# A change to a kernel

A Trainium2 kernel in raw Bass. Each change is traced through the code before it is run; then its result is given, and at the end why.

## The inputs

The reference program's inputs, by name, type and shape:

~~~text
x: float32 [8, 256, 512]
ctx_2048: float32 [8, 256, 512]
mask_BxS2_bk0: bool [8, 256]
L0_attn_q_weight: float32 [512, 512]
L0_attn_k_weight: float32 [512, 512]
L0_attn_v_weight: float32 [512, 512]
L0_attn_o_weight: float32 [512, 512]
L0_attn_q_bias: float32 [512]
L0_attn_k_bias: float32 [512]
L0_attn_v_bias: float32 [512]
L0_attn_o_bias: float32 [512]
L0_ffn_Wg: float32 [1408, 512]
L0_ffn_Wu: float32 [1408, 512]
L0_ffn_Wd: float32 [512, 1408]
L0_ffn_Wr: float32 [8, 512]
L0_ffn_Ag: float32 [8, 16, 512]
L0_ffn_Bg: float32 [8, 1408, 16]
L0_ffn_Au: float32 [8, 16, 512]
L0_ffn_Bu: float32 [8, 1408, 16]
L0_ffn_Ad: float32 [8, 16, 1408]
L0_ffn_Bd: float32 [8, 512, 16]
L1_attn_Wq: float32 [512, 512]
L1_attn_bq: float32 [512]
L1_attn_Wk: float32 [512, 512]
L1_attn_bk: float32 [512]
L1_attn_Wv: float32 [512, 512]
L1_attn_bv: float32 [512]
L1_attn_Wo: float32 [512, 512]
L1_attn_bo: float32 [512]
L1_xattn_ssm_kernel: float32 [32, 512]
L1_xattn_D: float32 [32]
L1_ffn_w1: float32 [2048, 512]
L1_ffn_b1: float32 [2048]
L1_ffn_ln_g: float32 [2048]
L1_ffn_ln_b: float32 [2048]
L1_ffn_w2: float32 [512, 2048]
L1_ffn_b2: float32 [512]
~~~

## The kernel

This version passes the check below. Parts that the changes do not touch are left out, as marked.

~~~python
from contextlib import ExitStack
import numpy as np
import concourse.bass as bass
from concourse import mybir
F32 = mybir.dt.float32
F32R = mybir.dt.float32r
BF16 = mybir.dt.bfloat16
ALU = mybir.AluOpType
ACT = mybir.ActivationFunctionType
AX = mybir.AxisListType
P = 128
B, T, D = 8, 256, 512
N = B * T
KT = D // P
CHUNK = 64
NC = N // CHUNK
# ... lines 17 to 22 left out
GROUPS1, HD1 = 8, 64
DFF, FT = 1408, 11
E_, R_ = 8, 16
INNER, IT = 2048, 16
SH, SD = 32, 8
TB = T // P
class Chain:
    def __init__(self, engine, sem, i=None, per=0):
        self.engine, self.sem, self.i, self.per, self.n = engine, sem, i, per, 0
    def step(self, instruction):
        instruction.then_inc(self.sem, 1)
        self.n += 1
        self.engine.wait_ge(self.sem, self.n if self.i is None else self.i * self.per + self.n)
    def close(self):
        assert self.i is None or self.n == self.per, (self.n, self.per)
class Maker:
    def __init__(self, nc, ctx):
        self.nc, self.ctx = nc, ctx
    def sb(self, name, shape, dt=F32, side="left"):
        return self.ctx.enter_context(self.nc.sbuf_tensor(name, shape, dt, side=side))
    def at(self, offset, name, shape, dt=F32):
        return self.nc.alloc_sbuf_tensor_at(name, shape, dt, offset=offset)
    def ps(self, name, shape, dt=F32):
        return self.ctx.enter_context(self.nc.psum_tensor(name, shape, dt))
# ... lines 47 to 57 left out
        mk = Maker(nc, ctx)
# ... lines 59 to 67 left out
        ones = mk.sb("a0_ones", [NC, P])
# ... lines 69 to 88 left out
        s_ = {n: sem(f"a0_{n}") for n in names}
# ... lines 90 to 311 left out
def attention0_core(nc, io, sem, keep):
    HALF = HEADS0 // 2
    SLOTS = HALF // 2
    NS = 2 * B
    RING = 3
# ... lines 317 to 322 left out
    ring_at, turn_at = {}, {}
# ... lines 324 to 345 left out
        mk = Maker(nc, ctx)
# ... lines 347 to 350 left out
        qs = [mk.sb(f"a1_qs{n}", [P, 2 * SLOTS, T], F32R) for n in range(2)]
        ks, vv = keep["ks"], keep["vv"]
        prob = mk.sb("a1_prob", [P, 4, 2, TB, T])
        rowmax = mk.sb("a1_rowmax", [P, 2, TB, HALF])
        negmax = mk.sb("a1_negmax", [HALF, 2, T], F32R)
        av = mk.sb("a1_av", [P, 2, HEADS0 // 4, T])
        rinv = mk.sb("a1_rinv", [P, 2, HALF])
        ctxt = mk.sb("a1_ctxt", [P, D])
        ring = [mk.ps(f"a1_ring{n}", [P, 512]) for n in range(RING)]
        sT = [mk.ps(f"a1_sT{n}", [P, 2, TB, T]) for n in range(2)]
        pav = mk.ps("a1_pav", [P, 2, T])
        ring_done, ring_read = sem("a1_ring_done"), sem("a1_ring_read")
# ... lines 363 to 365 left out
        sT_done, exp_done, av_done = sem("a1_sT_done"), sem("a1_exp_done"), sem("a1_av_done")
# ... lines 367 to 512 left out
                def claim(n):
                    if n >= RING:
                        pe.wait_ge(ring_read, n - RING + 1)
                    return ring[n % RING]
# ... lines 517 to 632 left out
    dst = staged_piece(raw, n)
# ... lines 634 to 636 left out
        src, dst = io["AuT" if a else "AgT"].rearrange("(k p) e -> p k e", p=P), dst.rearrange("p (k e) -> p k e", e=E_ * R_)
    else:
        src = io["AdT"].rearrange("(f p) e -> p f e", p=P)[:, AD_CUT[c][0]:AD_CUT[c][1], :]
        dst = dst.rearrange("p (f e) -> p f e", e=E_ * R_)
    sp.dma_start(dst, src).then_inc(landed, 16)
def attention0_finish(nc, io, sem, keep):
    NT = N // P
    RING, RR = 4, 8
# ... lines 645 to 647 left out
    rows = (Maker(nc, first).sb("x_first", [P, EARLY * TB, D], side="right"),
            fix.sb("x_rows1", [P, NT - EARLY * TB, D], side="right"))
# ... lines 650 to 654 left out
    with ExitStack() as ctx:
        mk = Maker(nc, ctx)
# ... lines 657 to 675 left out
        ones = mk.sb("a2_ones", [P, P])
# ... lines 677 to 690 left out
        s_ = {n: sem(f"a2_{n}") for n in names}
# ... lines 692 to 699 left out
        with nc.Block() as block:
# ... lines 701 to 760 left out
                dve.tensor_scalar(pdiag[:, :], keep["ident"][0:NC, 0:NC], peak[:, :], None, ALU.mult).then_inc(s_["pdiag_ready"], 1)
# ... lines 762 to 785 left out
                ch.step(dve.tensor_tensor(tdiag[:, :], tinv[0:NC, :], keep["ident"][0:NC, 0:NC], ALU.mult))
# ... lines 787 to 828 left out
            def _(act):
# ... lines 830 to 851 left out
                for i in range(B + 2):
                    if i + 2 < B:
                        rounded(i + 2)
                    for q in range(TB):
                        n = (i - 2) * TB + q
                        if 0 <= n < NT:
                            act.wait_ge(s_["root_ready"], n + 1)
                            act.activation(row_of(rows, n), row_of(rows, n), ACT.Identity, bias=stats[:, n, 8:9],
                                           scale=stats[:, n, 9:10])
# ... lines 861 to 897 left out
        mk = Maker(nc, ctx)
# ... lines 899 to 912 left out
def constants(nc, ctx):
    mk = Maker(nc, ctx)
    keep = dict(ident=mk.sb("ident", [P, P]), identb=mk.sb("identb", [P, P], BF16),
                neghalf=mk.sb("neghalf", [P, 1]))
    made = ctx.enter_context(nc.semaphore("identity_made"))
# ... lines 918 to 934 left out
def cross_attention(nc, io, sem, keep):
    NT = N // P
    HALF = HALF_FF
    rows, ct, cf, mask8, raw = (keep["rows1"][n] for n in ("rows", "ct", "cf", "mask8", "raw"))
# ... lines 939 to 955 left out
    with keep["rows1"]["held"], ExitStack() as ctx:
        mk = Maker(nc, ctx)
# ... lines 958 to 966 left out
        prob = gap[:, 2 * KT * P:2 * KT * P + 2 * T].rearrange("p (u t) -> p u t", u=2)
        probT = gap[:, 2 * KT * P + 2 * T:2 * KT * P + 4 * T].rearrange("p (u b t) -> p u b t", u=2, b=TB)
# ... lines 969 to 978 left out
        s_ = {n: sem(f"c_{n}") for n in names}
# ... lines 980 to 989 left out
        with nc.Block() as block:
# ... lines 991 to 1064 left out
            def _(act):
                for s in range(NT + 6):
# ... lines 1067 to 1074 left out
                    if 0 <= n < NT:
# ... lines 1076 to 1078 left out
                        act.activation(prob[:, n % 2, :], score[:, n % 2, :], ACT.Exp, bias=negmax[:, n:n + 1],
                                       accum_out=rowsum[:, n:n + 1]).then_inc(s_["exp_done"], 1)
# ... lines 1081 to 1147 left out
def attention1_front(mk, start):
    big = KT * D * 4
    return dict(w=[mk.at(start + h * 4 * big, f"d_w{h}", [P, 4, KT, D], F32R) for h in range(2)],
                high=mk.at(start + 8 * big, "d_high", [P, 2, 2, KT, T], F32R),
                xh=mk.at(start + 10 * big, "d_xh", [P, KT, T], F32R),
                xl=mk.at(start + 10 * big + big // 2, "d_xl", [P, KT, T], F32R),
                staging=[mk.at(start + (11 + n) * big, f"d_staging{n}", [P, KT, D]) for n in range(2)])
def expert_feedforward(nc, io, sem, keep):
    ER = E_ * R_
    SCALING = 2.0
    NS = B * FT
# ... lines 1159 to 1164 left out
    for step in range(-1, B + 1):
# ... lines 1166 to 1175 left out
    with own["rows"], own["held"], ExitStack() as ctx:
        mk = Maker(nc, ctx)
# ... lines 1178 to 1187 left out
        pick = mk.sb("f_pick", [P, 2, T])
        weigh = mk.sb("f_weigh", [P, 2, 2, T])
# ... lines 1190 to 1210 left out
        s_ = {n: sem(f"f_{n}") for n in names}
# ... lines 1212 to 1217 left out
        with nc.Block() as block:
# ... lines 1219 to 1263 left out
            def _(pe):
                def claim(item, b):
                    n = MISC[item, b]
                    if n >= 1:
                        pe.wait_ge(s_["misc_read"], n)
# ... lines 1269 to 1329 left out
                def down(t):
# ... lines 1331 to 1341 left out
                    if n < NS:
# ... lines 1343 to 1346 left out
                        for q in range(TB):
                            cols = slice(q * P, (q + 1) * P)
# ... lines 1349 to 1352 left out
                def turn_next(q):
# ... lines 1354 to 1356 left out
                    dst = gu[(NS - 3 + q) % 3][:, :, :].rearrange("p w t -> p (w t)")
# ... lines 1358 to 1369 left out
                for t in range(1, NS + 3):
                    b, s = t // FT, t % FT
                    ahead, tail = b + 1 < B, 1 <= b <= B
# ... lines 1373 to 1398 left out
            def _(act):
# ... lines 1400 to 1416 left out
                def fetch_masks(b, q):
# ... lines 1418 to 1420 left out
                    cols = slice(q * P, (q + 1) * P)
# ... lines 1422 to 1465 left out
                for t in range(NS + 3):
                    b, s = t // FT, t % FT
                    ahead, tail = b + 1 < B, 1 <= b < B
# ... lines 1469 to 1510 left out
            def _(dve):
# ... lines 1512 to 1555 left out
                def low_product(b):
                    dve.wait_ge(s_["a_done"], b + 1)
                    dve.wait_ge(s_["masks_ready"], (b + 1) * 2 * TB)
                    for j in range(2):
                        dve.tensor_tensor(raw_low[:, j, :, :], misc[:, :].rearrange("p (w t) -> p w t", w=2),
                                          pick[:, j, :].unsqueeze(1).broadcast_to([P, 2, T]), ALU.mult).then_inc(s_["low_ready"], 1)
# ... lines 1562 to 1580 left out
                def expand_low(e):
                    dve.wait_ge(s_["bg_high"], e + 1)
                    dve.tensor_tensor(bg[:, e % BR, 1, :, :], entry[:, e % 2, 0:2 * P].rearrange("p (w c) -> p w c", w=2),
                                      bg[:, e % BR, 0, :, :], ALU.subtract).then_inc(s_["bg_ready"], 1)
# ... lines 1585 to 1591 left out
                def take_one(b):
# ... lines 1593 to 1595 left out
                    dve.tensor_tensor(tw[:, 0, :], pt[0][:, 0:T], weigh[:, b % 2, 0, :], ALU.mult).then_inc(s_["one_read"], 1)
                def take_two(b):
                    dve.wait_ge(s_["taken"], (b + 1) * FT + 2)
                    dve.tensor_tensor(tw[:, 1, :], pt[1][:, 0:T], weigh[:, b % 2, 1, :], ALU.mult).then_inc(s_["two_read"], 1)
# ... lines 1600 to 1610 left out
                def normal(b):
                    for q in range(TB):
                        x = xt[:, b % XT, q, :]
                        dve.wait_ge(s_["root_ready"], b * TB + q + 1)
                        dve.tensor_scalar(x, x, stats[:, q, 6:7], stats[:, q, 9:10], ALU.subtract, ALU.mult
                                          ).then_inc(s_["x_ready"], 1)
                    dve.wait_ge(s_["x_ready"], (b + 1) * TB)
# ... lines 1618 to 1629 left out
                for t in range(NS + 3):
                    b, s = t // FT, t % FT
                    ahead, tail = b + 1 < B, b >= 1
# ... lines 1633 to 1655 left out
                    if tail and t < NS and s == 8:
                        normal(b - 1)
# ... lines 1658 to 1661 left out
                    if tail and t < NS and s == 3:
                        take_two(b - 1)
                    if tail and t < NS and s in (5, 6):
# ... lines 1665 to 1668 left out
                for q in range(TB):
                    dve.wait_ge(s_["nx_high"], q + 1)
                    src = gu[(NS - 3 + q) % 3][:, :, :].rearrange("p w t -> p (w t)").rearrange("p (k t) -> p k t", k=KT)
                    dve.tensor_tensor(nxl[:, :, q * P:(q + 1) * P], src, nxh[:, :, q * P:(q + 1) * P], ALU.subtract
                                      ).then_inc(s_["nx_low"], 1)
                for q in range(TB):
                    take_back(B - 1, q)
                normal(B - 1)
STAGES.append(expert_feedforward)
# ... lines 1678 to 1684 stand in the diff
    SUMMED = {(0, 0): 0, (0, 1): 1, (0, 2): 2, (1, 0): 3, (1, 1): 4, (1, 2): 5, (2, 0): 6, (2, 1): 7}
    MEANS_IN, SCALE_IN = 3, 3
    held = ExitStack()
    fix = Maker(nc, held)
    wmean, winv = fix.sb("g_wmean", [P, 2], side="right"), fix.sb("g_winv", [P, 2], side="right")
    front = keep["front1"]
# ... lines 1691 to 1698 stand in the diff
        return step + (0 if item[0] == "o" else 2 if item[0] == "x" else 1)
    ring_at = {}
    for step in STEPS:
        for item in ITEMS:
            if real(owner(step, item)) and (item[0] != "x" or owner(step, item)):
                ring_at[item, owner(step, item)] = len(ring_at)
    with ExitStack() as ctx:
        mk = Maker(nc, ctx)
        mk.sb("d_front", [P, FRONT // 4])
        beta = mk.sb("d_beta", [P, 2, KT])
        vrow = mk.sb("d_vrow", [P, D])
        orow = mk.sb("d_orow", [P, D])
# ... lines 1711 to 1724 stand in the diff
        wq = mk.sb("d_wq", [P, 2, INNER], BF16)
        offset = mk.sb("d_offset", [P, 2])
# ... lines 1727 to 1736 stand in the diff
        got_x = [sem(f"d_got_x{u}") for u in range(XT)]
        got_w = [sem(f"d_got_w{u}") for u in range(2)]
        sent_w = [sem(f"d_sent_w{u}") for u in range(2)]
        stored = sem("d_stored")
        wraw = [piece[:, :, :].rearrange("p k o -> p (k o)") for piece in staging]
        with nc.Block() as block:
            @block.sync
            def _(sp):
# ... lines 1745 to 1747 left out
                def load_piece(m):
                    if m < 2:
                        sp.wait_ge(s_["w_split"], m + 1)
                    elif m < PIECES + 2:
# ... lines 1752 to 1766 left out
                sp.dma_start(beta[:, :, :], io["b1qk"]).then_inc(s_["beta_in"], 16)
                load_x(1)
                sp.dma_start(vrow[:, :], io["b1v"].broadcast_to([P, D])).then_inc(s_["rows_in"], 16)
                sp.dma_start(orow[:, :], io["bo1"].broadcast_to([P, D])).then_inc(s_["rows_in"], 16)
# ... lines 1771 to 1795 left out
            def _(pool):
                pool.wait_ge(s_["rows_in"], 32)
                for step in STEPS:
# ... lines 1799 to 1802 left out
                    if real(b):
                        if b:
                            pool.wait_ge(s_["ring_read"], ring_at["x1", b] + 1)
                        else:
                            pool.wait_ge(got_x[0], 16)
                        for q in range(TB):
                            pool.tensor_tensor(xt[:, b, q, :], xt[:, b, q, :], orow[:, :], ALU.add
                                               ).then_inc(s_["orow_added"], 1)
                    b = step
                    if real(b):
                        for q in range(TB):
                            n = b * TB + q
                            pool.wait_ge(s_["var_ready"], n + 1)
# ... lines 1816 to 1821 left out
            def _(pe):
                def claim(item, b):
                    n = ring_at[item, b]
                    if n >= RING:
                        pe.wait_ge(s_["ring_read"], n - RING + 1)
                    return ring[n % RING]
                def turn_x(b, q):
                    dst = claim(f"x{q}", b)
                    pe.wait_ge(got_x[b % XT], 16 * (b // XT + 1))
                    for k in range(KT):
                        last = pe.transpose(dst[:, k * P:(k + 1) * P], xt[:, b, q, k * P:(k + 1) * P], keep["ident"][:, :])
                    last.then_inc(s_["ring_done"], 1)
                def project(b, wi, half):
                    dst = claim("qk"[wi] + str(half), b)
                    if half == 0 and wi == 0 and b:
                        pe.wait_ge(s_["ring_read"], ring_at["x1", b] + 1)
                    for f in range(2):
                        o, m = half * 2 + f, 0
                        for k in range(KT):
                            for hw, xs in ((0, xh), (1, xh), (0, xl)):
                                last = pe.matmul(dst[:, f * T:(f + 1) * T], w[hw][:, wi, k, o * P:(o + 1) * P], xs[:, k, :],
                                                 start=(m == 0), stop=(m == 3 * KT - 1))
                                m += 1
                    last.then_inc(s_["ring_done"], 1)
                def project_v(b, q):
                    dst, m = claim(f"v{q}", b), 0
                    pe.wait_ge(s_["w_split"], 1)
                    for k in range(KT):
                        for hw, xs in ((0, xh), (1, xh), (0, xl)):
                            last = pe.matmul(dst[:, :], xs[:, k, q * P:(q + 1) * P], w[hw][:, 2, k, :],
                                             start=(m == 0), stop=(m == 3 * KT - 1))
                            m += 1
                    last.then_inc(s_["ring_done"], 1)
# ... lines 1855 to 1900 stand in the diff
                    pe.wait_ge(s_["fl_done"], (b + 1) * PR)
                    pe.wait_ge(s_["w_split"], 2)
                    for k in range(KT):
                        for fs, hw in ((fh, 0), (fh, 1), (fl, 0)):
                            last = pe.matmul(dst[:, :], fs[:, k, q * P:(q + 1) * P], w[hw][:, 3, k, :],
# ... lines 1906 to 1925 stand in the diff
                        project_v(step + 1, 0)
                    if now:
                        values(step, PR - 1)
                    if nxt:
                        project_v(step + 1, 1)
                        scores(step + 1, 0)
                        scores(step + 1, 1)
                    if now:
# ... lines 1934 to 1947 stand in the diff
                    act.activation(w[0][:, n, :, :], staging[n % 2][:, :, :], ACT.Copy).then_inc(s_["w_high"], 1)
                def high_part(b, wi, half):
                    n = ring_at["qk"[wi] + str(half), b]
                    act.wait_ge(s_["ring_done"], n + 1)
                    for f in range(2):
# ... lines 1953 to 1961 stand in the diff
                        act.wait_ge(got_w[c % 2], 16 * (c // 2 + 1))
                        if c >= 2:
                            act.wait_ge(s_["wsum_ready"], c - 1)
                        act.activation(wq[:, c % 2, :], wraw[c % 2], ACT.Abs, accum_out=wsum[:, c:c + 1]
                                       ).then_inc(s_["wsum_ready"], 1)
                def scale_piece(c):
                    act.wait_ge(s_["winv_ready"], 2)
                    act.wait_ge(got_w[c % 2], 16 * (PIECES // 2 + c // 2 + 1))
                    act.activation(wraw[c % 2], wraw[c % 2], ACT.Identity, scale=winv[:, c // KT:c // KT + 1],
                                   bias=offset[:, 0:1]).then_inc(s_["w_scaled"], 1)
                def take_offset(c):
                    act.wait_ge(s_["w_clamped"], c + 1)
                    if c >= 2:
# ... lines 1975 to 1981 stand in the diff
                    if step == -1:
                        act.wait_ge(s_["beta_in"], 16)
                    for pr in range(PR):
                        if nxt:
                            high_part(step + 1, pr // 2, pr % 2)
# ... lines 1987 to 2017 stand in the diff
            @block.vector
            def _(dve):
                def split(n):
                    dve.wait_ge(s_["w_high"], n - 1)
                    dve.tensor_tensor(w[1][:, n, :, :], staging[n % 2][:, :, :], w[0][:, n, :, :], ALU.subtract
                                      ).then_inc(s_["w_split"], 1)
                def low_part(b, wi, half):
                    n = ring_at["qk"[wi] + str(half), b]
                    dve.wait_ge(s_["high_done"], b * 2 * KT + wi * KT + half * 2 + 2)
                    for f in range(2):
                        o = half * 2 + f
# ... lines 2029 to 2050 stand in the diff
                    dve.tensor_tensor(v[:, b % 2, q, :], ring[n % RING][:, :], vrow[:, :], ALU.add).then_inc(s_["ring_read"], 1)
                def residual(b, q):
                    n, x = ring_at[f"o{q}", b], xt[:, b, q, :]
                    dve.wait_ge(s_["ring_done"], n + 1)
                    dve.wait_ge(s_["orow_added"], b * TB + q + 1)
                    dve.tensor_tensor(x, ring[n % RING][:, :], x, ALU.add).then_inc(s_["ring_read"], 1)
                    dve.wait_ge(s_["ring_read"], n + 1)
                    tail.step(dve.bn_stats(stats[:, b, q, 0:6], x))
                    dve.bn_aggr(stats[:, b, q, 6:8], stats[:, b, q, 0:6]).then_inc(s_["var_ready"], 1)
                def normal(b, q):
                    x = xt[:, b, q, :]
                    dve.wait_ge(s_["root_ready"], b * TB + q + 1)
                    dve.tensor_scalar(x, x, stats[:, b, q, 6:7], stats[:, b, q, 1:2], ALU.subtract, ALU.mult
                                      ).then_inc(s_["x_ready"], 1)
                def means():
                    dve.wait_ge(s_["wall_ready"], 1)
                    for n in range(2):
                        mean = wmean[:, n:n + 1]
                        wm.step(dve.tensor_reduce(mean, wall[:, n * KT:(n + 1) * KT], AX.X, ALU.add))
                        wm.step(dve.tensor_scalar(mean, mean, 1.0 / (D * INNER), 1e-5, ALU.mult, ALU.max))
                        dve.reciprocal(winv[:, n:n + 1], mean).then_inc(s_["winv_ready"], 1)
                def clamp(c):
# ... lines 2073 to 2087 stand in the diff
                    if step == -1:
                        dve.wait_ge(s_["beta_in"], 16)
                    if real(step - 1):
                        normal(step - 1, 1)
                    for pr in range(PR):
                        if nxt:
# ... lines 2094 to 2121 stand in the diff
                    if SCALE_IN <= step < SCALE_IN + KT:
                        clamp(2 * (step - SCALE_IN))
                    if now:
# ... lines 2125 to 2145 stand in the diff
    return ap.rearrange("(b h i) f -> h b i f", b=B, i=2 * SD)[n]
def long_convolution(nc, io, sem, keep):
    NT = N // P
    FAR = SD // 2 - 1
    WIDE = SD + SD // 2
    BS = B * SD
    HALF = SD // 2
    COLS = HALF * SD + HALF
    YS = B * COLS
    RING = 4
    CR, QR, ZR = 3, 3, 2
    own_rows = Maker(nc, keep["ternary"]["held"]).sb("x_rows", [P, NT, D])
    keep["ternary"]["rows"] = rows = own_rows
    with ExitStack() as ctx:
        mk = Maker(nc, ctx)
# ... lines 2161 to 2169 left out
        py = [mk.ps(f"e_py{n}", [P, 512]) for n in range(RING)]
        pc = [mk.ps(f"e_pc{n}", [P, 512]) for n in range(2)]
# ... lines 2172 to 2175 left out
        s_ = {n: sem(f"e_{n}") for n in names}
# ... lines 2177 to 2194 left out
        with nc.Block() as block:
# ... lines 2196 to 2249 left out
            def _(act):
                def queries(n):
# ... lines 2252 to 2255 left out
                    dst = qx[:, n % QR, :, :, :, :].rearrange("p k b h w -> p (k b h) w")
                    act.activation(dst[:, :, 0:SD], src, ACT.Copy).then_inc(s_["q_ready"], 1)
                    act.activation(dst[:, :, SD:WIDE], src[:, :, 0:WIDE - SD], ACT.Copy).then_inc(s_["q_ready"], 1)
                def widen(n):
# ... lines 2260 to 2265 left out
                    dst = cx[:, n % CR, :, :, :, :].rearrange("p k b h w -> p (k b) h w")
                    act.activation(dst[:, :, :, 0:SD], src, ACT.Copy).then_inc(s_["c_wide"], 1)
                    act.activation(dst[:, :, :, SD:WIDE], src[:, :, :, 0:WIDE - SD], ACT.Copy).then_inc(s_["c_wide"], 1)
                def put(h):
# ... lines 2270 to 2272 left out
                    act.activation(pc[h % 2][:, 0:KT * BS].rearrange("p (n i) -> p n i", i=SD), every(h, 0, 1, SD)[:, :, 0, :],
                                   ACT.Copy).then_inc(s_["c_ready"], 1)
                def wraps(h):
                    act.wait_ge(s_["z_ready"], (h + 1) * KT)
                    for d in range(1, FAR + 1):
                        plane = planes[:, h % 2, :, HALF + d, :, :]
                        act.activation(plane[:, :, :, 0:d], plane[:, :, :, SD:SD + d], ACT.Copy).then_inc(s_["z_wrapped"], 1)
                def square(n):
                    act.wait_ge(s_["mean_ready"], n + 1)
                    act.activation(junk[:, n % 2, :], rows[:, n, :], ACT.Square, bias=stats[:, n, 1:2],
                                   accum_out=stats[:, n, 2:3]).then_inc(s_["square_ready"], 1)
                def normal(n):
                    act.wait_ge(s_["root_ready"], n + 1)
                    act.activation(rows[:, n, :], rows[:, n, :], ACT.Identity, bias=stats[:, n, 5:6], scale=stats[:, n, 4:5])
# ... lines 2287 to 2347 left out
            def _(dve):
# ... lines 2349 to 2360 left out
                def weigh(h):
                    u, n = h % 2, h // 2
                    if h % 2 == 0:
                        dve.wait_ge(s_["q_ready"], 2 * n + 2)
                    if h >= 2:
                        dve.wait_ge(s_["z_added"], h - 1)
                    for t in range(KT):
                        i = h * KT + t
                        dve.wait_ge(s_["y_done"], i + 1)
                        ys = py[i % RING][:, 0:YS].rearrange("p (b c) -> p b c", c=COLS)
                        y = ys[:, :, 0:HALF * SD].rearrange("p b (d i) -> p b d i", i=SD)
                        dve.tensor_tensor(own(u, t), y, query(t, h, 0, 1, HALF, SD), ALU.mult)
                        dve.tensor_tensor(opposite(u, t), ys[:, :, HALF * SD:COLS].unsqueeze(2).broadcast_to([P, B, 2, HALF]),
                                          query(t, h, HALF, HALF, 2, HALF), ALU.mult)
                        dve.tensor_tensor(moved(u, t), y[:, :, 1:1 + FAR, :], query(t, h, 0, 0, FAR, SD), ALU.mult
                                          ).then_inc(s_["z_ready"], 1)
# ... lines 2377 to 2393 left out
def ternary_feedforward(nc, io, sem, keep):
# ... lines 2395 to 2414 left out
    with own["held"], ExitStack() as ctx:
        mk = Maker(nc, ctx)
# ... lines 2417 to 2424 left out
        shift = mk.sb("g_shift", [P, INNER])
# ... lines 2426 to 2459 left out
        s_ = {n: sem(f"g_{n}") for n in names}
# ... lines 2461 to 2463 left out
        with nc.Block() as block:
# ... lines 2465 to 2513 left out
            def _(act):
# ... lines 2515 to 2524 left out
                for s in STEPS:
# ... lines 2526 to 2542 left out
                    if t is not None:
                        act.wait_ge(s_["mean_ready"], t + 1)
                        act.activation(junk[:, 0, :], ha[:, t % 3, :], ACT.Square, bias=hs[:, t, 1:2],
                                       accum_out=hs[:, t, 2:3]).then_inc(s_["var1"], 1)
                    t = tile_at(s, 0)
                    if t is not None:
# ... lines 2549 to 2551 left out
                        act.activation(q1f[:, t % 2, :, :], pq1[:, :].rearrange("p (k t) -> p k t", k=KT), ACT.Identity,
                                       bias=minus[:, :]).then_inc(s_["turn_read"], 1)
# ... lines 2554 to 2568 left out
            def _(pe):
                def claim(item):
                    n = turn_at[item]
                    if n >= 1:
                        pe.wait_ge(s_["turn_read"], n)
# ... lines 2574 to 2632 left out
            def _(dve):
# ... lines 2634 to 2637 left out
                def group_scales(g):
# ... lines 2639 to 2650 left out
                    high = lhigh[:, of].bitcast(F32)
# ... lines 2652 to 2664 left out
                dve.tensor_tensor(takes[:, 0:1], keep["ident"][0:4, 1:2], keep["ident"][0:4, 3:4], ALU.add).then_inc(s_["consts"], 1)
# ... lines 2666 to 2772 left out
        keep = constants(nc, ctx)
# ... lines 2774 to 2795 left out
~~~

## The check

Each version is built for the chip and then run in the instruction-level simulator with its race detector on. The run must end, and the outputs must be finite and agree with the reference within bounds. A version can fail by a data race, a semaphore race, a deadlock, NaN or inf, wrong values, a read of memory that it has not written, or a refusal by the build. The simulator fills memory that was never written with NaN and refuses most reads of bytes that still belong to an earlier tile. The race detector takes semaphore waits and drains, with what follows from them, as order. Queue order serves between TensorE's matmuls and transposes, except in the row-tile case below; on another engine it does not order a compute instruction's write after an earlier compute instruction's read, whatever the distance. It also counts as data races, when nothing orders them, two engines on one PSUM bank and 32-partition quadrant, reads included; two matmuls from different row tiles of one tiling mode into one bank and quadrant; and two Pool instructions in which different Q7 cores both read or both write the same 16 partitions, the cores being counted from each operand's start partition. A wait on an engine's compute instruction covers its earlier compute instructions. Most reads of SBUF or PSUM bytes last written under another tensor's name are refused, padding included.

## Change 1, to the kernel above

~~~diff
--- before.py
+++ after.py
@@ -1678,7 +1678,8 @@
 def attention1(nc, io, sem, keep):
     G = GROUPS1
     PR = G // 2
-    RING = 4
+    RING = 3
+    SETS = 2
     XT = 4
     STEPS = range(-2, B)
     PIECES = 2 * KT
@@ -1691,8 +1692,7 @@
     w, high, xh, xl, staging = (front[n] for n in ("w", "high", "xh", "xl", "staging"))
     keep["ternary"] = dict(held=held, wmean=wmean, winv=winv)
     SCALE = G ** -0.5
-    ITEMS = ("q0", "q1", "k0", "k1", "v0", "v1", "s00", "s01", "s10", "s11", "o0", "s20", "s21", "s30", "s31", "x0", "x1",
-             "o1", "max")
+    ITEMS = ("q0", "q1", "k0", "k1", "v0", "v1", "o0", "x0", "x1", "o1")
     def real(b):
         return 0 <= b < B
     def owner(step, item):
@@ -1711,14 +1711,12 @@
         xt = mk.sb("d_x", [P, B, TB, D])
         low = mk.sb("d_low", [P, 2, 2, KT, T], F32R)
         v = mk.sb("d_v", [P, 2, TB, D])
-        ones = mk.sb("d_ones", [P, HD1])
-        which = mk.sb("d_which", [P, PR])
-        pick = mk.sb("d_pick", [P, PR, P], F32R)
-        nmax = mk.sb("d_nmax", [P, TB, P])
-        nmaxT = mk.sb("d_nmaxT", [P, T], F32R)
-        prob = mk.sb("d_prob", [P, 4, 2, TB, T])
-        rinv = mk.sb("d_rinv", [P, 2, T])
-        feat = mk.sb("d_feat", [P, PR, T])
+        nmax = mk.sb("d_nmax", [P, PR, 2, TB])
+        shift = mk.sb("d_shift", [P, PR, 2, TB])
+        total = mk.sb("d_total", [P, PR, 2, TB])
+        rinv = mk.sb("d_rinv", [P, PR, 2, TB])
+        prob = mk.sb("d_prob", [P, PR, 2, TB, T])
+        probT = mk.sb("d_probT", [P, 2, 2, TB, T])
         fh = mk.sb("d_fh", [P, PR, T], F32R)
         fl = mk.sb("d_fl", [P, PR, T], F32R)
         stats = mk.sb("d_stats", [P, B, TB, 8])
@@ -1727,10 +1725,11 @@
         wsum = mk.sb("d_wsum", [P, PIECES])
         wall = mk.sb("d_wall", [P, PIECES])
         ring = [mk.ps(f"d_ring{n}", [P, 512]) for n in range(RING)]
-        st = mk.ps("d_st", [P, 2, TB, T])
-        pav = [mk.ps(f"d_pav{n}", [P, 2, T]) for n in range(2)]
-        names = ("rows_in", "beta_in", "w_high", "w_split", "made", "ring_done", "ring_read", "xh_done", "high_done", "sT_done", "exp_done",
-                 "av_done", "av_steps", "feat_done", "fh_done", "fl_done", "orow_added", "tail_steps", "var_ready",
+        square = [[mk.ps(f"d_square{u}{e}", [P, TB, T]) for e in range(2)] for u in range(SETS)]
+        pav = mk.ps("d_pav", [P, T])
+        names = ("rows_in", "beta_in", "w_high", "w_split", "made", "ring_done", "ring_read", "xh_done", "high_done", "scores_done",
+                 "max_done", "shift_done", "exp_done", "rinv_done", "prob_ready", "turned_done", "even_done", "odd_done",
+                 "av_done", "fh_done", "fl_done", "orow_added", "tail_steps", "var_ready",
                  "eps_added", "root_ready", "x_ready", "wsum_ready", "wall_ready", "wmean_steps", "winv_ready", "w_scaled",
                  "w_clamped", "w_ready")
         s_ = {n: sem(f"d_{n}") for n in names}
@@ -1855,46 +1854,48 @@
                 def scores(b, pr):
                     if pr == 0:
                         pe.wait_ge(s_["ring_read"], ring_at["k1", b] + 1)
-                    dst = [claim(f"s{pr}{e}", b) for e in range(2)]
+                    n = b * PR + pr
+                    if pr >= SETS:
+                        pe.wait_ge(s_["exp_done"], 2 * TB * (n - SETS + 1))
+                    elif b:
+                        pe.wait_ge(s_["even_done"], (b - 1) * PR + PR - SETS + pr + 1)
+                        pe.wait_ge(s_["odd_done"], (b - 1) * PR + PR - SETS + pr + 1)
+                    dst = square[pr % SETS]
                     for q in range(TB):
                         cols = slice(q * P, (q + 1) * P)
                         for m, (qs, ks) in enumerate(((high, high), (high, low), (low, high))):
                             for e in range(2):
                                 rows = slice(e * HD1, (e + 1) * HD1)
-                                last = pe.matmul(dst[e][:, q * T:(q + 1) * T], qs[rows, b % 2, 0, pr, cols],
+                                last = pe.matmul(dst[e][:, q, :], qs[rows, b % 2, 0, pr, cols],
                                                  ks[rows, b % 2, 1, pr, :], start=(m == 0), stop=(m == 2))
                                 if q == TB - 1 and m == 2:
-                                    last.then_inc(s_["ring_done"], 1)
-                def turned_scores(b, pr):
-                    if pr == 0:
-                        pe.wait_ge(s_["ring_read"], ring_at["max", b] + 1)
+                                    last.then_inc(s_["scores_done"], 1)
+                def turn_probabilities(b, pr):
                     n = b * PR + pr
-                    if n >= 1:
-                        pe.wait_ge(s_["exp_done"], n)
-                    for t in range(TB):
-                        cols = slice(t * P, (t + 1) * P)
-                        for m, (ks, qs) in enumerate(((high, high), (low, high), (high, low))):
-                            for e in range(2):
-                                rows = slice(e * HD1, (e + 1) * HD1)
-                                pe.matmul(st[:, e, t, :], ks[rows, b % 2, 1, pr, cols], qs[rows, b % 2, 0, pr, :],
-                                          start=(m == 0), stop=False)
-                        for e in range(2):
-                            rows = slice(e * HD1, (e + 1) * HD1)
-                            last = pe.matmul(st[:, e, t, :], pick[rows, pr, :], nmaxT[rows, :], start=False, stop=True)
-                    last.then_inc(s_["sT_done"], 1)
+                    if pr < SETS:
+                        pe.wait_ge(s_["exp_done"], 2 * TB * (b * PR + PR - SETS + pr + 1))
+                    else:
+                        pe.wait_ge(s_["even_done"], n - SETS + 1)
+                        pe.wait_ge(s_["odd_done"], n - SETS + 1)
+                    pe.wait_ge(s_["prob_ready"], n + 1)
+                    for e in range(2):
+                        for t in range(TB):
+                            for q in range(TB):
+                                last = pe.transpose(square[pr % SETS][e][:, t, q * P:(q + 1) * P],
+                                                    prob[:, pr, e, q, t * P:(t + 1) * P], keep["ident"][:, :])
+                        last.then_inc(s_["turned_done"], 1)
                 def values(b, j):
                     n = b * PR + j
-                    pe.wait_ge(s_["exp_done"], n + 1)
-                    if n >= 2:
-                        pe.wait_ge(s_["feat_done"], n - 1)
+                    pe.wait_ge(s_["even_done"], n + 1)
+                    pe.wait_ge(s_["odd_done"], n + 1)
+                    if n:
+                        pe.wait_ge(s_["fl_done"], n)
                     for t in range(TB):
                         for e in range(2):
                             g = 2 * j + e
-                            pe.matmul(pav[n % 2][e * HD1:(e + 1) * HD1, 0, :], v[:, b % 2, t, g * HD1:(g + 1) * HD1],
-                                      prob[:, n % 4, e, t, :], start=(t == 0), stop=(t == TB - 1), skip_group_check=True)
-                        for e in range(2):
-                            last = pe.matmul(pav[n % 2][e * HD1:(e + 1) * HD1, 1, :], ones[:, :], prob[:, n % 4, e, t, :],
-                                             start=False, stop=(t == TB - 1), skip_group_check=True)
+                            last = pe.matmul(pav[e * HD1:(e + 1) * HD1, :], v[:, b % 2, t, g * HD1:(g + 1) * HD1],
+                                             probT[:, n % 2, e, t, :], start=(t == 0), stop=(t == TB - 1),
+                                             skip_group_check=True)
                     last.then_inc(s_["av_done"], 1)
                 def outputs(b, q):
                     dst, m = claim(f"o{q}", b), 0
@@ -1906,20 +1907,14 @@
                                              start=(m == 0), stop=(m == 3 * KT - 1))
                             m += 1
                     last.then_inc(s_["ring_done"], 1)
-                def turn_max(b):
-                    dst = claim("max", b)
-                    pe.wait_ge(s_["ring_read"], ring_at["s31", b] + 1)
-                    for q in range(TB):
-                        last = pe.transpose(dst[:, q * P:(q + 1) * P], nmax[:, q, :], keep["ident"][:, :])
-                    last.then_inc(s_["ring_done"], 1)
-                pe.wait_ge(s_["made"], 6)
+                pe.wait_ge(s_["made"], 2)
                 for step in STEPS:
                     now, nxt, far = real(step), real(step + 1), real(step + 2)
                     for pr in range(PR):
                         if nxt:
                             project(step + 1, pr // 2, pr % 2)
                         if now:
-                            turned_scores(step, pr)
+                            turn_probabilities(step, pr)
                             if pr >= 1:
                                 values(step, pr - 1)
                     if nxt:
@@ -1934,14 +1929,13 @@
                         outputs(step, 0)
                     if nxt:
                         scores(step + 1, 2)
-                        scores(step + 1, 3)
                     if far and step + 2:
                         turn_x(step + 2, 0)
                         turn_x(step + 2, 1)
+                    if nxt:
+                        scores(step + 1, 3)
                     if now:
                         outputs(step, 1)
-                    if nxt:
-                        turn_max(step + 1)
             @block.scalar
             def _(act):
                 def split(n):
@@ -1953,9 +1947,23 @@
                         o = half * 2 + f
                         act.activation(high[:, b % 2, wi, o, :], ring[n % RING][:, f * T:(f + 1) * T], ACT.Identity,
                                        bias=beta[:, wi, o:o + 1]).then_inc(s_["high_done"], 1)
+                def exponentials(b, pr):
+                    n = b * PR + pr
+                    act.wait_ge(s_["shift_done"], n + 1)
+                    for e in range(2):
+                        for q in range(TB):
+                            act.activation(prob[:, pr, e, q, :], square[pr % SETS][e][:, q, :], ACT.Exp, scale=SCALE,
+                                           bias=shift[:, pr, e, q:q + 1], accum_out=total[:, pr, e, q:q + 1]
+                                           ).then_inc(s_["exp_done"], 1)
+                def fetch_even(b, pr):
+                    n = b * PR + pr
+                    act.wait_ge(s_["turned_done"], 2 * n + 1)
+                    act.activation(probT[:, n % 2, 0, :, :], square[pr % SETS][0][:, :, :], ACT.Copy
+                                   ).then_inc(s_["even_done"], 1)
                 def feature_high(b, j):
-                    act.wait_ge(s_["feat_done"], b * PR + j + 1)
-                    act.activation(fh[:, j, :], feat[:, j, :], ACT.Copy).then_inc(s_["fh_done"], 1)
+                    n = b * PR + j
+                    act.wait_ge(s_["av_done"], n + 1)
+                    act.activation(fh[:, j, :], pav[:, :], ACT.Copy).then_inc(s_["fh_done"], 1)
                 def magnitudes(step, place):
                     if (step, place) in SUMMED:
                         c = SUMMED[step, place]
@@ -1975,7 +1983,7 @@
                         act.wait_ge(sent_w[c % 2], 16 * (c // 2))
                     act.activation(wq[:, c % 2, :], wraw[c % 2], ACT.Identity, bias=offset[:, 1:2]
                                    ).then_inc(s_["w_ready"], 1)
-                act.wait_ge(s_["made"], 6)
+                act.wait_ge(s_["made"], 2)
                 split(2)
                 for step in STEPS:
                     now, nxt, far = real(step), real(step + 1), real(step + 2)
@@ -1987,31 +1995,29 @@
                         if step == -1 and pr == 3:
                             split(3)
                         if now:
-                            n = step * PR + pr
-                            act.wait_ge(s_["sT_done"], n + 1)
-                            if n >= 4:
-                                act.wait_ge(s_["av_done"], n - 3)
-                            act.activation(prob[:, n % 4, :, :, :], st[:, :, :, :], ACT.Exp, scale=SCALE).then_inc(s_["exp_done"], 1)
-                            if pr >= 2:
-                                feature_high(step, pr - 2)
+                            fetch_even(step, pr)
+                            if pr:
+                                feature_high(step, pr - 1)
                             if pr == 0 and step > SCALE_IN:
                                 scale_piece(2 * (step - SCALE_IN - 1) + 1)
                             if pr == 1:
                                 magnitudes(step, 0)
+                            if pr == 2 and step > SCALE_IN:
+                                take_offset(2 * (step - SCALE_IN - 1) + 1)
                     if now:
-                        if step > SCALE_IN:
-                            take_offset(2 * (step - SCALE_IN - 1) + 1)
-                        feature_high(step, PR - 2)
                         feature_high(step, PR - 1)
-                        magnitudes(step, 1)
                         if SCALE_IN <= step < SCALE_IN + KT:
                             scale_piece(2 * (step - SCALE_IN))
-                    if far and step + 2:
-                        for q in range(TB):
-                            n = ring_at[f"x{q}", step + 2]
-                            act.wait_ge(s_["ring_done"], n + 1)
-                            act.activation(xh[:, :, q * P:(q + 1) * P], ring[n % RING][:, :].rearrange("p (k t) -> p k t", k=KT),
-                                           ACT.Copy).then_inc(s_["xh_done"], 1)
+                        magnitudes(step, 1)
+                    for pr in range(PR):
+                        if nxt:
+                            exponentials(step + 1, pr)
+                        if far and step + 2 and pr == 1:
+                            for q in range(TB):
+                                n = ring_at[f"x{q}", step + 2]
+                                act.wait_ge(s_["ring_done"], n + 1)
+                                act.activation(xh[:, :, q * P:(q + 1) * P], ring[n % RING][:, :].rearrange("p (k t) -> p k t", k=KT),
+                                               ACT.Copy).then_inc(s_["xh_done"], 1)
                     magnitudes(step, 2)
                     if SCALE_IN <= step < SCALE_IN + KT:
                         take_offset(2 * (step - SCALE_IN))
@@ -2029,22 +2035,33 @@
                         last = dve.scalar_tensor_tensor(low[:, b % 2, wi, o, :], ring[n % RING][:, f * T:(f + 1) * T],
                                                         beta[:, wi, o:o + 1], high[:, b % 2, wi, o, :], ALU.add, ALU.subtract)
                     last.then_inc(s_["ring_read"], 1)
-                def features(b, j):
+                def fetch_odd(b, pr):
+                    n = b * PR + pr
+                    dve.wait_ge(s_["turned_done"], 2 * n + 2)
+                    dve.tensor_copy(probT[:, n % 2, 1, :, :], square[pr % SETS][1][:, :, :]).then_inc(s_["odd_done"], 1)
+                def feature_low(b, j):
                     n = b * PR + j
-                    dve.wait_ge(s_["av_done"], n + 1)
-                    av.step(dve.reciprocal(rinv[:, n % 2, :], pav[n % 2][:, 1, :]))
-                    if n >= PR:
-                        dve.wait_ge(s_["fl_done"], n - PR + 1)
-                    dve.tensor_tensor(feat[:, j, :], pav[n % 2][:, 0, :], rinv[:, n % 2, :], ALU.mult).then_inc(s_["feat_done"], 1)
-                def feature_low(b, j):
-                    dve.wait_ge(s_["fh_done"], b * PR + j + 1)
-                    dve.tensor_tensor(fl[:, j, :], feat[:, j, :], fh[:, j, :], ALU.subtract).then_inc(s_["fl_done"], 1)
+                    dve.wait_ge(s_["fh_done"], n + 1)
+                    dve.tensor_tensor(fl[:, j, :], pav[:, :], fh[:, j, :], ALU.subtract).then_inc(s_["fl_done"], 1)
                 def maxima(b, pr):
+                    n = b * PR + pr
                     for e in range(2):
-                        n = ring_at[f"s{pr}{e}", b]
-                        dve.wait_ge(s_["ring_done"], n + 1)
-                        dve.tensor_reduce(nmax[:, :, e * HD1 + pr], ring[n % RING][:, :].rearrange("p (q t) -> p q t", t=T),
-                                          AX.X, ALU.max, negate=True).then_inc(s_["ring_read"], 1)
+                        dve.wait_ge(s_["scores_done"], 2 * n + e + 1)
+                        dve.tensor_reduce(nmax[:, pr, e, :], square[pr % SETS][e][:, :, :], AX.X, ALU.max, negate=True
+                                          ).then_inc(s_["max_done"], 1)
+                    dve.wait_ge(s_["max_done"], 2 * n + 2)
+                    dve.tensor_scalar(shift[:, pr, :, :], nmax[:, pr, :, :], SCALE, None, ALU.mult).then_inc(s_["shift_done"], 1)
+                def inverse_total(b, pr):
+                    n = b * PR + pr
+                    dve.wait_ge(s_["exp_done"], 2 * TB * (n + 1))
+                    dve.reciprocal(rinv[:, pr, :, :], total[:, pr, :, :]).then_inc(s_["rinv_done"], 1)
+                def weigh(b, pr):
+                    n = b * PR + pr
+                    dve.wait_ge(s_["rinv_done"], n + 1)
+                    square_of = prob[:, pr, :, :, :].rearrange("p e q t -> p (e q) t")
+                    dve.tensor_tensor(square_of, square_of,
+                                      rinv[:, pr, :, :].rearrange("p e q -> p (e q)").unsqueeze(2).broadcast_to([P, 2 * TB, T]),
+                                      ALU.mult).then_inc(s_["prob_ready"], 1)
                 def value_rows(b, q):
                     n = ring_at[f"v{q}", b]
                     dve.wait_ge(s_["ring_done"], n + 1)
@@ -2073,15 +2090,9 @@
                     dve.wait_ge(s_["w_scaled"], c + 1)
                     dve.tensor_scalar(wraw[c % 2], wraw[c % 2], ROUND - 1.0, ROUND + 1.0, ALU.max, ALU.min
                                       ).then_inc(s_["w_clamped"], 1)
-                av, tail, wm = (Chain(dve, s_[n]) for n in ("av_steps", "tail_steps", "wmean_steps"))
-                dve.memset(ones[:, :], 1.0).then_inc(s_["made"], 1)
-                dve.memset(nmax[:, :, :], 0.0).then_inc(s_["made"], 1)
-                dve.tensor_tensor(which[:, :], keep["ident"][:, 0:PR], keep["ident"][:, HD1:HD1 + PR], ALU.add
-                                  ).then_inc(s_["made"], 1)
+                tail, wm = (Chain(dve, s_[n]) for n in ("tail_steps", "wmean_steps"))
                 dve.memset(offset[:, 0:1], ROUND).then_inc(s_["made"], 1)
                 dve.memset(offset[:, 1:2], -ROUND).then_inc(s_["made"], 1)
-                dve.wait_ge(s_["made"], 5)
-                dve.tensor_copy(pick[:, :, :], which[:, :].unsqueeze(2).broadcast_to([P, PR, P])).then_inc(s_["made"], 1)
                 split(2)
                 for step in STEPS:
                     now, nxt, far = real(step), real(step + 1), real(step + 2)
@@ -2094,28 +2105,26 @@
                             low_part(step + 1, pr // 2, pr % 2)
                         if step == -1 and pr == 3:
                             split(3)
-                        if now and pr >= 2:
-                            features(step, pr - 2)
-                        if now and pr >= 3:
-                            feature_low(step, pr - 3)
+                        if now:
+                            if pr + 1 < PR:
+                                if pr + 1 >= SETS:
+                                    inverse_total(step, pr + 1)
+                                weigh(step, pr + 1)
+                            fetch_odd(step, pr)
+                            if pr:
+                                feature_low(step, pr - 1)
                         if pr == 1 and step > SCALE_IN:
                             clamp(2 * (step - SCALE_IN - 1) + 1)
                     if step == MEANS_IN:
                         means()
-                    if now:
-                        features(step, PR - 2)
-                        feature_low(step, PR - 3)
                     if step == -1:
                         dve.wait_ge(s_["rows_in"], 32)
                     if nxt:
                         value_rows(step + 1, 0)
                     if now:
-                        features(step, PR - 1)
-                        feature_low(step, PR - 2)
+                        feature_low(step, PR - 1)
                     if nxt:
                         value_rows(step + 1, 1)
-                    if now:
-                        feature_low(step, PR - 1)
                     if nxt:
                         maxima(step + 1, 0)
                         maxima(step + 1, 1)
@@ -2125,21 +2134,21 @@
                         residual(step, 0)
                     if nxt:
                         maxima(step + 1, 2)
-                        maxima(step + 1, 3)
-                    if now:
-                        normal(step, 0)
                     if far and step + 2:
                         for q in range(TB):
                             n = ring_at[f"x{q}", step + 2]
                             dve.wait_ge(s_["xh_done"], (step + 1) * TB + q + 1)
                             dve.tensor_tensor(xl[:, :, q * P:(q + 1) * P], ring[n % RING][:, :].rearrange("p (k t) -> p k t", k=KT),
                                               xh[:, :, q * P:(q + 1) * P], ALU.subtract).then_inc(s_["ring_read"], 1)
+                    if nxt:
+                        maxima(step + 1, 3)
+                        inverse_total(step + 1, 0)
+                        weigh(step + 1, 0)
                     if now:
+                        normal(step, 0)
                         residual(step, 1)
                     if nxt:
-                        n = ring_at["max", step + 1]
-                        dve.wait_ge(s_["ring_done"], n + 1)
-                        dve.tensor_copy(nmaxT[:, :], ring[n % RING][:, 0:T]).then_inc(s_["ring_read"], 1)
+                        inverse_total(step + 1, 1)
                 normal(B - 1, 1)
 STAGES.append(attention1)
 def by_heads(ap, n):
~~~

### Trace

1. Hunks in order.
- RING 4→3, SETS=2.
- ITEMS loses the `s..` items and `max`, leaving 10 ring items.
- SBUF: `ones, which, pick, nmaxT, feat` go. `nmax, shift, total, rinv` are [P,4,2,2], `prob` is [P,4,2,2,256], `probT` is [P,2,2,2,256].
- PSUM: `square[2][2]` [P,2,256] and one `pav` [P,256]; new semaphores.
- PE: `scores` writes `square`; `turn_probabilities` transposes `prob` into `square`; `values` reads `probT`; `turn_max` goes; `made` 6→2; `scores(3)` moves after `turn_x`.
- ACT: `exponentials`, `fetch_even`; `feature_high` reads `pav`; loop reordered.
- DVE: `fetch_odd`, `feature_low` on `pav`, `maxima`, `inverse_total`, `weigh`; memsets cut; loop reordered.

2. Space. PSUM holds 3 ring banks, 4 squares of 2·256·4 = 2048 bytes and `pav` of 1024 bytes: 8 banks at most, and `pav` shares only with itself unless the allocator packs, with nothing after it. In SBUF `prob` stays 16384 bytes. `probT` adds 8192. Removed: `ones` 256, `pick` 2048, `nmax` 1024, `nmaxT` 1024, `rinv` 2048, `feat` 4096, `which` 16, total 10512. The four new small tiles take 256. The sum shrinks.

3. Does the ring order match ITEMS? PE claims q0,q1,k0,k1,v0,v1 (step+1), o0, x0,x1, o1; that is the ITEMS order. DVE increments `ring_read` in `low_part` ×4, `value_rows` ×2, `residual(0)`, xl ×2, `residual(1)`, in the same order. At step -2 only `far` holds and `step + 2` is 0, so no item exists. At step -1 the indices are q0..v1 = 0..5, x0 = 6, x1 = 7. ACT waits `xh_done` count (step+1)·2+q+1 = 1, 2 on DVE's side, matching ACT's first two copies. `made` has two increments and both waits ask 2.

4. Deadlock, step -1. PE: `scores(0,0)`, `scores(0,1)` wait `ring_read`≥4 only. `scores(0,2)` waits `exp_done`≥4·(2-2+1)=4. ACT `exponentials(0,0)` waits `shift_done`≥1, given by DVE `maxima(0,0)` after `value_rows`. `turn_x(1,0)` claims n=6, needing `ring_read`≥4; n=7 needs ≥5. ACT runs exp(0,0), exp(0,1), xh copies, exp(0,2), exp(0,3). DVE runs `maxima(0,2)`, xl, `maxima(0,3)`. `scores(0,3)` needs `exp_done`≥8, given before the xh copies. Every wait has an earlier producer.

5. Deadlock, step 0. PE `project(1,0,0)` waits x1's read (8), already in step -1. `turn_probabilities(0,0)` waits `exp_done`≥4·(2+0+1)=12 and `prob_ready`≥1 from `weigh(0,0)` at the end of step -1. DVE pr=0: `low_part`, `weigh(0,1)` (`rinv_done`≥2, from `inverse_total(0,1)`), `fetch_odd(0,0)` (`turned_done`≥2). `turn(0,1)` waits 16 and `prob_ready`≥2. `turn(0,2)` waits even/odd ≥1, `prob_ready`≥3 from DVE pr=1. `values(0,1)` waits `fl_done`≥1, from `feature_low(0,0)` in DVE pr=1, behind `fh_done`≥1, ACT pr=1 behind `av_done`≥1. The claims q1,k0,k1 need reads of items three back, all issued earlier. `prob_ready` and `rinv_done` each count 0,1,2,3 per batch in order. `outputs(0,0)` waits `fl_done`≥4 from `feature_low(0,3)`, placed after `value_rows(1,0)`, which needs v0, issued before `values(0,3)`. `turn_x(2,1)` claims x1, needing v1's read, and o1 needs o0's read by `residual(0,0)`, before `maxima(1,2)`. At step 7 `nxt` is false and the same chain holds. The ACT weight steps: `take_offset` of the odd piece at pr==2 waits `clamp` at DVE pr==1, which waits `scale_piece` at ACT pr==0; acyclic. The DMA lines 1745–1795 that feed `got_w` are partly left out.

6. PSUM sharing of `square`. `maxima` (DVE) reads e=0 after `scores_done`≥2n+1 while PE finishes e=1 in another bank. The two row tiles write separate banks, as before. But row tile e writes only `square[u][e]`, and transposes are full-array. ACT exp follows `shift_done`, behind `max_done`≥2n+2. `scores(pr≥2)` waits the exps of pr-2, which follow the maxima. `turn(pr<2)` waits exps of pr+2. `fetch_even` reads bank 0 on ACT, `fetch_odd` bank 1 on DVE, while PE may write only bank 1 before `turned_done` 2n+2. `scores(b+1,0)` waits even/odd ≥ 4b+3, the fetch of pr=2; pr=1 waits 4b+4. Both close.

7. `pav`. `values(n)` waits `fl_done`≥n, which follows `fh_done`≥n, so both readers are done. ACT and DVE read in sequence through `fh_done`. Each e starts its group in its own quadrants 0–1 or 2–3, which the Trainium skill's page "PSUM — Partial Sum Buffer" treats as independent.

8. `probT[:, n % 2]` rewrite. `fetch_even(n)` waits `turned_done`≥2n+1; that transpose follows `values(n-2)` on PE (for pr=0, `values(b-1,2)` ran in the previous step), and a wait covers earlier PE work. Closed, likewise for `fetch_odd`.

9. `prob` and `total` rewrite by `exponentials(b+1,pr)`. The wait `shift_done` comes from DVE after `weigh(b,pr)` and `inverse_total(b,pr)`, and after `scores_done` of b+1, which covers PE's transposes of b. Ordered.

10. Same-engine rewrites on DVE. `shift[:, pr]` for b+1 against ACT's read for b: DVE waited `exp_done`≥4(n+1) in `inverse_total(b,pr)` earlier. `nmax[:, pr]` rewritten for b+1 against DVE's own read by `tensor_scalar`: that incremented `shift_done`, ACT waited it, DVE waited `exp_done`; closed. `rinv[:, pr]` rewritten by `inverse_total(b+1,pr)` against `weigh(b,pr)`'s read: `prob_ready` → PE turn → `scores_done` → `shift_done` → `exp_done`, which it waits. `weigh` reads `prob` after `rinv_done`, behind the exp wait.

11. `fh[:, j]`, `fl[:, j]` rewrite. `feature_high(b+1,j)` waits `av_done`, behind `outputs(b,1)` on PE and behind `fl_done`≥n, which covers DVE's earlier read of `fh`. `feature_low` follows through `fh_done`. The removed `feat_done` waits are thereby replaced.

12. Removed waits. `turned_scores` read `high`/`low` late; now on PE only `scores(b)` reads slot b%2, earlier, and `high_part(b+2)` waits a later `ring_done`. `v[:, b % 2]` is read by `values(b)` after `value_rows(b,1)`: `odd_done` comes from DVE later, covering it. On ACT `wq` and `wraw`: `scale_piece` now precedes `magnitudes(step,1)`; SUMMED ends at step 2 and scaling starts at step 3, so they never share a step. The xh copy of step+2 waits `ring_done` of x, after `project_v(step+1)`; DVE's earlier `xh` read is covered by `ring_read` waits on PE.

13. Semaphores. `scores_done` is incremented by two row-tile matmuls into different banks, in queue order on one engine, as `ring_done` was. Each new semaphore has a single incrementing engine.

14. Values and operands. `square[e][:, q, :]` holds rows of query block q over 256 keys; `shift` = −max·SCALE, exp(SCALE·s + shift), `total` the row sum. The transpose puts key block t on partitions and query block q in columns, as `values` contracts with `v[:, b%2, t]`. Exp with `accum_out` appears in `cross_attention`; DVE instructions take one PSUM input each. fp32 transposes fill each bank fully, all 512 columns written before the fetch.

15. No fault follows from the printed lines. The riskiest new accesses are the rewrites of `square` by `scores(b+1, 0/1)` and `turn_probabilities`, closed by the `even_done`/`odd_done` and `exp_done` waits. The forecast is a pass.

Verdict before the run: it passes the check (chance of passing: 77 in 100).

### Result

The version passed the check.

## Why change 1 passed

A near version failed with a data race:

~~~text
PsumBankConflict: PSUM bank conflict (core 0): Activation READ(d_pav) and the earlier PE WRITE(d_pav) both use PSUM bank 7, partitions 0-31, and nothing orders them: the earlier instruction is PE instruction #7557 and engine Activation is only synchronized with PE instructions through #7550.
Prior Instruction I-17527 :  PE Matmult out=[dt.float32@d_pav_set+256:[[512, 64], [1, 256]]] in=[dt.float32@d_probT_set+1280:[[2048, 128], [1, 256]], dt.float32@d_v_set+640:[[2048, 128], [1, 64]]] start_tensor_calc=False stop_tensor_calc=True tile_size=(128, 64) tile_position=(0, 0) 
[cut]
~~~

From that version to this one (the hunks that bear on the fault; 4 others are left out):

~~~diff
--- before.py
+++ after.py
@@ -1727,5 +1727,5 @@
         ring = [mk.ps(f"d_ring{n}", [P, 512]) for n in range(RING)]
         square = [[mk.ps(f"d_square{u}{e}", [P, TB, T]) for e in range(2)] for u in range(SETS)]
-        pav = mk.ps("d_pav", [P, 2, T])
+        pav = mk.ps("d_pav", [P, T])
         names = ("rows_in", "beta_in", "w_high", "w_split", "made", "ring_done", "ring_read", "xh_done", "high_done", "scores_done",
                  "max_done", "shift_done", "exp_done", "rinv_done", "prob_ready", "turned_done", "even_done", "odd_done",
@@ -1889,10 +1889,10 @@
                     pe.wait_ge(s_["even_done"], n + 1)
                     pe.wait_ge(s_["odd_done"], n + 1)
-                    if n >= 2:
-                        pe.wait_ge(s_["fl_done"], n - 1)
+                    if n:
+                        pe.wait_ge(s_["fl_done"], n)
                     for t in range(TB):
                         for e in range(2):
                             g = 2 * j + e
-                            last = pe.matmul(pav[e * HD1:(e + 1) * HD1, n % 2, :], v[:, b % 2, t, g * HD1:(g + 1) * HD1],
+                            last = pe.matmul(pav[e * HD1:(e + 1) * HD1, :], v[:, b % 2, t, g * HD1:(g + 1) * HD1],
                                              probT[:, n % 2, e, t, :], start=(t == 0), stop=(t == TB - 1),
                                              skip_group_check=True)
@@ -1964,5 +1964,5 @@
                     n = b * PR + j
                     act.wait_ge(s_["av_done"], n + 1)
-                    act.activation(fh[:, j, :], pav[:, n % 2, :], ACT.Copy).then_inc(s_["fh_done"], 1)
+                    act.activation(fh[:, j, :], pav[:, :], ACT.Copy).then_inc(s_["fh_done"], 1)
                 def magnitudes(step, place):
                     if (step, place) in SUMMED:
@@ -1997,6 +1997,6 @@
                         if now:
                             fetch_even(step, pr)
-                            if pr >= 2:
-                                feature_high(step, pr - 2)
+                            if pr:
+                                feature_high(step, pr - 1)
                             if pr == 0 and step > SCALE_IN:
                                 scale_piece(2 * (step - SCALE_IN - 1) + 1)
~~~

The weak place is `pav`. The starting kernel had two `pav` tensors of 2·256·4 = 2048 bytes, a bank each. Now one bank serves PE, ACT and DVE. The line that holds it is `pe.wait_ge(s_["fl_done"], n)` in `values`. `feature_low` waits on `fh_done`, so both readers of result n−1 have finished before PE writes n. `av_done` and `fh_done` then order ACT and DVE behind PE.

The near version split one bank into halves, `pav = mk.ps("d_pav", [P, 2, T])`, and waited only for `fl_done` ≥ n − 1. The message names PE write I-17527 in bank 7, partitions 0-31:
- `d_pav_set+256` is half 1.
- `d_probT_set+1280` = 1024 + 256 gives odd n, e=0, t=1.
- `d_v_set+640` = 512 + 128 gives g=2, so j=1.

The message names the reader only as an Activation read of `d_pav`, and `feature_high` is the one printed ACT read of it. Its `av_done` wait covers the j=1 write for every j ≥ 1, and the previous batch's reads had ended before that write. That leaves `feature_high(step, pr - 2)` at pr=2, reading half 0. Its waits, `av_done` of j=0 and `turned_done` in `fetch_even`, both name PE work issued before that write.

The rule comes from the message and from the Trainium skill's page "PSUM — Partial Sum Buffer": two engines collide per bank and quadrant, even at different addresses. Moving the read to `feature_high(step, pr - 1)` lets the tighter wait be met before ACT blocks on the next transpose. A chip run of either version: not run.

The trace in hindsight. Step 7 decided it: `fl_done` ≥ n follows `fh_done` ≥ n, so both readers are done before PE rewrites `pav`. Step 15 ranked `square` as the riskiest access, yet the near version broke on `pav`.

Step 3 says "ACT waits `xh_done`". DVE waits on it and ACT increments it; the counts 1 and 2 are right. The space sums (10512, 8192, 256) and the waits in steps 4 to 6 recount correctly.

Step 5 rested on left-out DMA lines, step 2 on a guess about PSUM packing, and step 14 partly on likeness to `cross_attention`. The pass settles these for the build and the simulator only.

To carry over. When a PSUM buffer is double-buffered or shrunk, compute which bank each half occupies. If the halves share a bank and quadrant, the next matmul must wait for every reader of the previous result, not of the one two back, or those readers must wait for that matmul.
